# A change to a kernel

A Trainium2 kernel in raw Bass. Each change is traced through the code before it is run; then its result is given, and at the end why.

## The inputs

From the reference program:

~~~python
kernel_name = 'mk_prb_d1_jaxref_r2_6c33f7'
_drawn_inputs = setup_inputs
def setup_inputs(seed: int=0):
    np.random.seed(seed)
    _w = jnp.asarray
    def _L0_attn_setup():
        import jax, jax.numpy as jnp
        import numpy as np
        def _parallel_scan_affine(log_a, b):
            T = log_a.shape[1]
            la, bv = (log_a, b)
            stride = 1
            while stride < T:
                la_prev = jnp.roll(la, stride, axis=1).at[:, :stride, :].set(0.0)
                bv_prev = jnp.roll(bv, stride, axis=1).at[:, :stride, :].set(0.0)
                bv = jnp.exp(la) * bv_prev + bv
                la = la + la_prev
                stride *= 2
            return bv
        key = jax.random.key(seed)
        kx, kwz, kwh = jax.random.split(key, 3)
        B, T, D = (4, 2048, 512)
        x = jax.random.normal(kx, (B, T, D), dtype=jnp.float32)
        Wz = jax.random.normal(kwz, (D, D), dtype=jnp.float32) * 0.02
        bz = jnp.zeros((D,), dtype=jnp.float32)
        Wh = jax.random.normal(kwh, (D, D), dtype=jnp.float32) * 0.02
        bh = jnp.zeros((D,), dtype=jnp.float32)
        return {'x': x, 'Wz': Wz, 'bz': bz, 'Wh': Wh, 'bh': bh}
    _L0_attn_in = _L0_attn_setup()
    def _L0_ffn_setup():
        import jax, jax.numpy as jnp
        import numpy as np
        FEATURES = 512
        D_IN = 512
        def fp8_gemm_optimized(x, input_scale, kernel, kernel_scale):
            s_in = input_scale[0]
            s_k = kernel_scale[0]
            x_q = (x.astype(jnp.float32) / s_in).astype(jnp.float8_e4m3fn)
            k_q = (kernel.astype(jnp.float32) / s_k).astype(jnp.float8_e4m3fn)
            y = jnp.dot(x_q.astype(jnp.float32), k_q.astype(jnp.float32), preferred_element_type=jnp.float32)
            return y * (s_in * s_k)
        key = jax.random.key(seed)
        kx, kk, kb = jax.random.split(key, 3)
        x = jax.random.normal(kx, (4, 4096, D_IN), dtype=jnp.float32)
        limit = np.sqrt(6.0 / (D_IN + FEATURES)).astype(np.float32)
        kernel = jax.random.uniform(kk, (D_IN, FEATURES), dtype=jnp.float32, minval=-limit, maxval=limit).astype(jnp.bfloat16)
        input_scale = jnp.ones((1,), dtype=jnp.float32)
        kernel_scale = jnp.ones((1,), dtype=jnp.float32)
        bias = jnp.zeros((FEATURES,), dtype=jnp.bfloat16)
        return {'x': x, 'kernel': kernel, 'input_scale': input_scale, 'kernel_scale': kernel_scale, 'bias': bias}
    _L0_ffn_in = _L0_ffn_setup()
    _d = {'L0_attn_x': _L0_attn_in['x'], 'L0_attn_Wz': _L0_attn_in['Wz'], 'L0_attn_bz': _L0_attn_in['bz'], 'L0_attn_Wh': _L0_attn_in['Wh'], 'L0_attn_bh': _L0_attn_in['bh'], 'L0_ffn_kernel': _L0_ffn_in['kernel'], 'L0_ffn_input_scale': _L0_ffn_in['input_scale'], 'L0_ffn_kernel_scale': _L0_ffn_in['kernel_scale'], 'L0_ffn_bias': _L0_ffn_in['bias']}
    _x0 = _d['L0_attn_x']
    _d['L0_attn_x'] = jax.random.normal(jax.random.fold_in(jax.random.key(seed), 1), (4, 2048, 512), dtype=_x0.dtype)
    del _x0
    return _d
def setup_inputs(seed=0):
    import zlib
    import numpy as np
    out = dict(_drawn_inputs(seed))
    spreads = {'L0_attn_bz': (0.0, 0.8), 'L0_attn_bh': (0.0, 0.1), 'L0_ffn_bias': (0.0, 0.1)}
    factors = {}
    for name, (base, spread) in spreads.items():
        noise = np.random.default_rng([zlib.crc32(name.encode()), seed]).standard_normal(out[name].shape)
        drawn = base * np.exp(spread * noise) if base else spread * noise
        out[name] = jnp.asarray(drawn.astype(out[name].dtype))
    for name, factor in factors.items():
        out[name] = (out[name] * factor).astype(out[name].dtype)
    return out
~~~

## The kernel

This version passes the check below. Parts that the changes do not touch are left out, as marked.

~~~python
from contextlib import ExitStack
import concourse.bass as bass
from concourse import mybir
from concourse.alu_op_type import AluOpType as ALU
ACT = mybir.ActivationFunctionType
AX_X = mybir.AxisListType.X
F32, F16, BF16 = mybir.dt.float32, mybir.dt.float16, mybir.dt.bfloat16
F8, U32, I32 = mybir.dt.float8e4, mybir.dt.uint32, mybir.dt.int32
P = 128
EPS = 1e-5
A_EPS = 1e-8
XN_SCALE = 2.0 ** 10
W_TOP = 2.0 ** 14
W_LEAST = 2.0 ** -40
EXPONENT = 0x7F800000
E4M3_LEAST = 2.0 ** -6
E4M3_ROUND = 1.5 * 2.0 ** 20
E4M3_OVER = 7.33e35
SAFE_S_IN_SQUARED = 2.0 ** -6
def later(value):
    return not isinstance(value, int) or value > 0
def gated_scan_kernel(nc, x_in, wz_in, bz_in, wh_in, bh_in, kern_in, s_in_in, s_k_in, bias_in, out):
    B, SEQ, D = x_in.shape
    E = wz_in.shape[0]
    GT = 512
    TT = GT // P
    KB = D // P
    EB = E // P
    G = B * SEQ // GT
    CHUNKS = SEQ // GT
    XR = B
# ... lines 32 to 37 stand in the diff
        def ps(name, shape, dt):
            return ctx.enter_context(nc.psum_tensor(name, shape, dt))
        def sem(name):
            return ctx.enter_context(nc.semaphore(name))
        x = sb("x_ring", [P, XR, TT, D], F32)
        wnat = sb("w_natural", [P, 2, EB, D], F32)
        kern = sb("kern", [P, KB, E], BF16)
        gate_rows = sb("gate_rows", [2 * EB, P], F32)
        bias_row16 = sb("bias_row16", [EB, P], BF16)
        bias_row = sb("bias_row", [EB, P], F32)
# ... lines 48 to 53 stand in the diff
        s_product = sb("s_product", [P, 1], F32)
        s_scaled = sb("s_scaled", [P, 2], F32)
        s_inverse = sb("s_inverse", [P, 2], F32)
        row_sum = sb("row_sum", [P, 2, EB], F32)
        row_pow = sb("row_pow", [P, 2, EB], F32)
        row_low = sb("row_low", [P, 2, EB], F32)
        row_inv = sb("row_inv", [P, 2, EB], F32)
        unscale = sb("unscale", [P, 2, EB], F32)
        bh_part = sb("bh_part", [P, EB], F32)
        bh_scaled = sb("bh_scaled", [P, EB], F32)
        w_hi = sb("w_hi", [P, 2, KB, E], F16)
        w_lo = sb("w_lo", [P, 2, KB, E], F16)
        kq = sb("kq", [P, EB, KB, P], BF16)
        kv = sb("kv", [P, EB, KB, P], F32)
        km = sb("km", [P, EB, KB, P], F32)
        qv = sb("qv", [P, D], F32)
        qm = sb("qm", [P, D], F32)
        qt = sb("qt", [P, D], F32)
        qr = sb("qr", [P, D], F32)
        stats = sb("stats", [P, 4, 6], F32)
        moments = sb("moments", [P, 4, 2], F32)
# ... lines 75 to 79 left out
        n_hi = sb("n_hi", [P, 2, TT, D], F16)
        n_lo = sb("n_lo", [P, 2, TT, D], F16)
        n_q = sb("n_q", [P, 2, TT, D], BF16)
        n_bf = sb("n_bf", [P, 2, D], BF16)
        n_f8 = sb("n_f8", [P, 2, D], F8)
        x_hi = sb("x_hi", [P, 2, TT, KB, P], F16)
        x_lo = sb("x_lo", [P, 2, TT, KB, P], F16)
        x_q = sb("x_q", [P, 2, TT, KB, P], BF16)
        z = sb("z", [P, 2, GT], F32)
        one_minus_z = sb("one_minus_z", [P, 2, GT], F32)
        a = sb("a", [P, 2, GT], F32)
        b = sb("b", [P, 2, GT], F32)
        h = sb("h", [P, 2, GT], F32)
        h_last = sb("h_last", [P, B, EB], F32)
        y_bf = sb("y_bf", [P, 2, GT], BF16)
        y_biased = sb("y_biased", [P, 2, GT], BF16)
        hy = sb("hy", [P, 2, GT], F32)
        out_sb = sb("out_sb", [P, 2, TT, E], F32)
        pz = ps("pz", [P, TT, P], F32)
        ph = ps("ph", [P, 2, TT, P], F32)
        py = ps("py", [P, TT, P], F32)
        po = ps("po", [P, 2, TT, P], F32)
# ... lines 102 to 114 stand in the diff
        row_sums_ready = sem("row_sums_ready")
        w_scaled = sem("w_scaled")
        w_turned = sem("w_turned")
        w_hi_ready = sem("w_hi_ready")
        w_lo_ready = sem("w_lo_ready")
        bias_row_ready = sem("bias_row_ready")
        cols_turned = sem("cols_turned")
        cols_ready = sem("cols_ready")
        bh_ready = sem("bh_ready")
        kv_ready = sem("kv_ready")
        km_chain = sem("km_chain")
        km_ready = sem("km_ready")
        kq_chain = sem("kq_chain")
        kq_ready = sem("kq_ready")
        x_rounding = sem("x_rounding")
        sp_waited = sem("sp_waited")
        pool_waited = sem("pool_waited")
        dve_waited = sem("dve_waited")
        stats_done = sem("stats_done")
        moments_done = sem("moments_done")
        rstd_chain = sem("rstd_chain")
        shift_ready = sem("shift_ready")
        xn_ready = sem("xn_ready")
        n_bf_ready = sem("n_bf_ready")
        n_lo_ready = sem("n_lo_ready")
        n_bf_used = sem("n_bf_used")
        n_q_ready = sem("n_q_ready")
# ... lines 142 to 147 left out
        b_ready = sem("b_ready")
        h_ready = sem("h_ready")
        h_last_ready = sem("h_last_ready")
        y_ready = sem("y_ready")
        y_biased_ready = sem("y_biased_ready")
        hy_ready = sem("hy_ready")
        turned_back = sem("turned_back")
        out_ready = sem("out_ready")
        def bits(ap):
            return ap.bitcast(U32)
        def flat(ap):
            return ap.rearrange("p t c -> p (t c)")
        HEAD = 2
        ROUNDS = (G - HEAD) // B
        def all_groups(eng, group):
            for g in range(HEAD):
                group(g, g % B, g // B)
            with eng.Fori(0, ROUNDS) as c:
                for j in range(HEAD, HEAD + B):
                    group(c * B + j, j % B, c + j // B)
            for g in range(HEAD + ROUNDS * B, G):
# ... lines 169 to 174 stand in the diff
            return out[r, bass.ds(q * GT, GT), :].rearrange("(t p) d -> p t d", p=P)
        block = ctx.enter_context(nc.Block())
# ... lines 177 to 190 stand in the diff
                if later(g * EB - EB):
                    sp.wait_ge(ph_done, g * EB - EB)
                sp.sem_inc(sp_waited, 1)
                sp.dma_start_transpose(x_hi[:, i].rearrange("p t k c -> p (t k) c"), flat(n_hi[:, i])).then_inc(hi_turned[i], 16)
                sp.dma_start_transpose(x_lo[:, i].rearrange("p t k c -> p (t k) c"), flat(n_lo[:, i])).then_inc(lo_turned[i], 16)
                sp.wait_ge(n_q_ready, g * TT + TT)
                sp.sem_inc(sp_waited, 1)
                if later(g * EB - EB):
                    sp.wait_ge(py_done, g * EB - EB)
                sp.sem_inc(sp_waited, 1)
                sp.dma_start_transpose(x_q[:, i].rearrange("p t k c -> p (t k) c"), flat(n_q[:, i])).then_inc(q_turned[i], 16)
            def store(g, r, q):
# ... lines 203 to 209 stand in the diff
            def group(g, r, q):
                if later(g - 1) and there(g + 2, G):
                    sp.dma_start(x[:, (r + 2) % XR], x_rows((r + 2) % XR, q + (r + 2) // XR)).then_inc(
                        x_loaded[(r + 2) % XR], 16)
                if later(g):
                    if r:
                        store(g - 1, r - 1, q)
                    else:
                        store(g - 1, XR - 1, q - 1)
# ... lines 219 to 227 stand in the diff
            nc.gpsimd.memset(minus_half[:], -0.5).then_inc(consts_ready, 1)
            nc.gpsimd.memset(h_last[:], 0.0).then_inc(consts_ready, 1)
            pool.wait_ge(consts_ready, 3)
            nc.gpsimd.affine_select(out=ident[:], in_=ident[:], compare_op=ALU.not_equal, fill=1.0, base=0,
                                    pattern=[[-1, P]], channel_multiplier=1).then_inc(consts_ready, 1)
            def scale_of_tile(t, i):
                pool.wait_ge(moments_done, t + 1)
                if later(t - 3):
                    pool.wait_ge(xn_ready, t - 3)
                pool.sem_inc(pool_waited, 1)
                nc.gpsimd.tensor_scalar(var_eps[:, i:i + 1], moments[:, i, 1:2], XN_SCALE ** -2, EPS * XN_SCALE ** -2,
                                        ALU.mult, ALU.add).then_inc(rstd_chain, 1)
                pool.wait_ge(rstd_chain, t * 3 + 1)
                nc.gpsimd.tensor_tensor(rstd[:, i:i + 1], var_eps[:, i:i + 1], minus_half[:], ALU.pow).then_inc(rstd_chain, 1)
                pool.wait_ge(rstd_chain, t * 3 + 2)
                nc.gpsimd.tensor_tensor(mean_rstd[:, i:i + 1], moments[:, i, 0:1], rstd[:, i:i + 1],
                                        ALU.mult).then_inc(rstd_chain, 1)
                pool.wait_ge(rstd_chain, t * 3 + 3)
                pool.sem_inc(pool_waited, 1)
                nc.gpsimd.tensor_scalar(shift[:, i:i + 1], mean_rstd[:, i:i + 1], -1.0, 0.0,
                                        ALU.mult, ALU.add).then_inc(shift_ready, 1)
            def round_kernel(eb):
                pool.wait_ge(km_ready, eb + 1)
                nc.gpsimd.tensor_tensor(kv[:, eb], kv[:, eb], km[:, eb], ALU.add).then_inc(kq_chain, 1)
                pool.wait_ge(kq_chain, eb * 3 + 1)
                nc.gpsimd.tensor_tensor(kv[:, eb], kv[:, eb], km[:, eb], ALU.subtract).then_inc(kq_chain, 1)
                pool.wait_ge(kq_chain, eb * 3 + 2)
                nc.gpsimd.tensor_scalar(km[:, eb], kv[:, eb], E4M3_OVER, 0.0, ALU.mult, ALU.mult).then_inc(kq_chain, 1)
                pool.wait_ge(kq_chain, eb * 3 + 3)
# ... lines 257 to 286 stand in the diff
                    act.wait_ge(n_lo_ready, t - 3)
                nc.scalar.activation(xn[:, i], x[:, xslot, i], ACT.Identity, scale=rstd[:, i:i + 1],
                                     bias=shift[:, i:i + 1]).then_inc(xn_ready, 1)
            def high_parts(t, i, slot, turns):
# ... lines 291 to 302 stand in the diff
                for w in range(2):
                    act.wait_ge(w_turned, 2 * eb + w + 1)
                    nc.scalar.activation(w_hi[:, w, :, eb * P:(eb + 1) * P], pw[:, w], ACT.Copy).then_inc(w_hi_ready, 1)
            def scale_kernel(eb):
# ... lines 307 to 335 stand in the diff
                    else:
# ... lines 337 to 357 stand in the diff
                    nc.scalar.activation(y_bf[:, eb % 2], flat(py[:]), ACT.Copy, scale=s_product[:]).then_inc(y_ready, 1)
            all_groups(act, group)
        @block.vector
        def _(dve):
            v = nc.vector
            count = [0]
            def chain(ins):
                count[0] += 1
                ins.then_inc(setup, 1)
                dve.wait_ge(setup, count[0])
            def tile_stats(t, i, xslot):
                v.bn_stats(stats[:, i], x[:, xslot, i]).then_inc(stats_done, 1)
            def tile_moments(t, i):
                dve.wait_ge(stats_done, t + 1)
                if later(t - 3):
                    dve.wait_ge(shift_ready, t - 3)
                dve.sem_inc(dve_waited, 1)
                v.bn_aggr(moments[:, i], stats[:, i]).then_inc(moments_done, 1)
            def scale_w(eb):
                dve.wait_ge(row_sums_ready, 2 * eb + 2)
                chain(v.tensor_scalar(bits(row_pow[:, :, eb]), bits(row_sum[:, :, eb]), EXPONENT, None, ALU.bitwise_and))
                chain(v.tensor_scalar(row_low[:, :, eb], row_pow[:, :, eb], W_LEAST, None, ALU.max))
                chain(v.reciprocal(row_inv[:, :, eb], row_low[:, :, eb]))
                for w in range(2):
                    v.tensor_scalar(wnat[:, w, eb], wnat[:, w, eb], row_inv[:, w, eb:eb + 1], W_TOP,
                                    ALU.mult, ALU.mult).then_inc(w_scaled, 1)
                v.tensor_scalar(unscale[:, :, eb], row_low[:, :, eb], 1.0 / (W_TOP * XN_SCALE), None, ALU.mult)
            def split_w_lo(eb):
                for w in range(2):
                    cut = slice(eb * P, (eb + 1) * P)
                    dve.wait_ge(w_hi_ready, 2 * eb + w + 1)
                    v.tensor_tensor(w_lo[:, w, :, cut], pw[:, w], w_hi[:, w, :, cut], ALU.subtract).then_inc(w_lo_ready, 1)
            def scale_bh(eb):
                chain(v.tensor_tensor(bh_part[:, eb:eb + 1], cols[:, EB + eb:EB + eb + 1], row_inv[:, 1, eb:eb + 1],
                                      ALU.mult))
                v.tensor_scalar(bh_scaled[:, eb:eb + 1], bh_part[:, eb:eb + 1], W_TOP * XN_SCALE, None,
                                ALU.mult).then_inc(bh_ready, 1)
            def kernel_power(eb):
                dve.wait_ge(kv_ready, eb + 1)
                v.tensor_scalar(bits(km[:, eb]), bits(kv[:, eb]), EXPONENT, None, ALU.bitwise_and).then_inc(km_chain, 1)
                dve.wait_ge(km_chain, eb + 1)
                v.tensor_scalar(km[:, eb], km[:, eb], E4M3_LEAST, E4M3_ROUND, ALU.max, ALU.mult).then_inc(km_ready, 1)
            ROUNDING = 6
            def round_e4m3(dst, src, inverse, base):
                v.tensor_scalar(qv[:], src, inverse, None, ALU.mult).then_inc(x_rounding, 1)
                dve.wait_ge(x_rounding, base + 1)
                v.tensor_scalar(bits(qm[:]), bits(qv[:]), EXPONENT, None, ALU.bitwise_and).then_inc(x_rounding, 1)
                dve.wait_ge(x_rounding, base + 2)
                v.tensor_scalar(qt[:], qm[:], E4M3_LEAST, E4M3_ROUND, ALU.max, ALU.mult).then_inc(x_rounding, 1)
                dve.wait_ge(x_rounding, base + 3)
                v.tensor_tensor(qr[:], qv[:], qt[:], ALU.add).then_inc(x_rounding, 1)
                dve.wait_ge(x_rounding, base + 4)
                v.tensor_tensor(qm[:], qr[:], qt[:], ALU.subtract).then_inc(x_rounding, 1)
                dve.wait_ge(x_rounding, base + 5)
                v.tensor_scalar(qv[:], qm[:], E4M3_OVER, 0.0, ALU.mult, ALU.mult).then_inc(x_rounding, 1)
# ... lines 413 to 447 stand in the diff
            v.reciprocal(s_inverse[:], s_scaled[:])
# ... lines 449 to 472 stand in the diff
                    dve.wait_ge(stored[r % 2], (q * 2 + r // 2) * 16)
                cut = slice(eb * P, (eb + 1) * P)
                v.tensor_tensor(out_sb[:, r % 2, :, cut], x[:, r, :, cut], po[:, eb % 2], ALU.add).then_inc(out_ready, 1)
# ... lines 476 to 483 stand in the diff
                    dve.wait_ge(z_ready, s + 1)
                    if not later(g):
# ... lines 486 to 496 stand in the diff
                        elif r:
                            add_x(s - 1, EB - 1, r - 1, q)
                        else:
                            add_x(s - 1, EB - 1, B - 1, q - 1)
                    dve.wait_ge(a_ready, s + 1)
                    dve.wait_ge(b_ready, s + 1)
                    if later(s - 3):
# ... lines 504 to 510 stand in the diff
                                    ALU.add).then_inc(y_biased_ready, 1)
                    dve.wait_ge(h_ready, s + 1)
                    dve.wait_ge(y_biased_ready, s + 1)
                    if later(s - 1):
                        dve.wait_ge(turned_back, s - 1)
# ... lines 516 to 528 stand in the diff
        @block.tensor
        def _(pe):
            def turn_w(eb):
                for w in range(2):
                    pe.wait_ge(w_scaled, 2 * eb + w + 1)
                    if eb:
                        pe.wait_ge(w_lo_ready, 2 * eb + w - 1)
                    for kb in range(KB):
                        last = pe.transpose(pw[:, w, kb], wnat[:, w, eb, kb * P:(kb + 1) * P], ident[:])
                    last.then_inc(w_turned, 1)
            def project(dst, w, eb, slot, turns):
                cut = slice(eb * P, (eb + 1) * P)
                if turns is not None:
                    pe.wait_ge(hi_turned[slot], turns * 16)
                for kb in range(KB):
                    pe.matmul(dst, w_hi[:, w, kb, cut], x_hi[:, slot, :, kb], start=(kb == 0), stop=False)
# ... lines 545 to 550 stand in the diff
            def turn_back(s, eb):
                pe.wait_ge(hy_ready, s + 1)
                if later(s - 1):
                    pe.wait_ge(out_ready, s - 1)
                for t in range(TT):
# ... lines 556 to 567 stand in the diff
                    s = g * EB + eb
                    turns = 2 * q + r // 2 + 1 if eb == 0 else None
# ... lines 570 to 579 stand in the diff
                    if later(s):
                        turn_back(s - 1, (eb - 1) % 4)
                        pe.wait_ge(y_ready, s)
                    else:
                        pe.wait_ge(cols_ready, 1)
                    if not later(g):
                        pe.wait_ge(kq_ready, eb + 1)
                    if eb == 0:
                        pe.wait_ge(q_turned[slot], turns * 16)
                    for kb in range(KB):
                        last = pe.matmul(py[:], kq[:, eb, kb], x_q[:, slot, :, kb], start=(kb == 0), stop=(kb == KB - 1))
                    last.then_inc(py_done, 1)
            all_groups(pe, group)
            turn_back(STEPS - 1, EB - 1)
_INS = ['L0_attn_x', 'L0_attn_Wz', 'L0_attn_bz', 'L0_attn_Wh', 'L0_attn_bh', 'L0_ffn_kernel',
        'L0_ffn_input_scale', 'L0_ffn_kernel_scale', 'L0_ffn_bias']
def kernel(**inputs):
    import numpy as _np
    import concourse.bacc as _bacc
    from concourse import mybir as _mybir
    from concourse.bass_utils import run_bass_kernel_spmd as _run
# ... lines 601 to 611 left out
~~~

## The check

Each version is built for the chip and then run in the instruction-level simulator with its race detector on. The run must end, and the outputs must be finite and agree with the reference within bounds. A version can fail by a data race, a semaphore race, a deadlock, NaN or inf, wrong values, a read of memory that it has not written, or a refusal by the build. The simulator fills memory that was never written with NaN and refuses most reads of bytes that still belong to an earlier tile. The race detector takes semaphore waits and drains, with what follows from them, as order. Queue order serves between TensorE's matmuls and transposes, except in the row-tile case below; on another engine it does not order a compute instruction's write after an earlier compute instruction's read, whatever the distance. It also counts as data races, when nothing orders them, two engines on one PSUM bank and 32-partition quadrant, reads included; two matmuls from different row tiles of one tiling mode into one bank and quadrant; and two Pool instructions in which different Q7 cores both read or both write the same 16 partitions, the cores being counted from each operand's start partition. A wait on an engine's compute instruction covers its earlier compute instructions. Most reads of SBUF or PSUM bytes last written under another tensor's name are refused, padding included.

## Change 1, to the kernel above

~~~diff
--- before.py
+++ after.py
@@ -32,6 +32,8 @@
     TILES, STEPS = TT * G, EB * G
     assert B == 4 and TT == 4 and KB == 4 and EB == 4 and G == 16 and CHUNKS == 4
     STATS_AHEAD, SPLIT_AHEAD = 7, 6
+    FIRST_STATS = [[TT + 1, TT + 2], [TT + 3, TT + 4], [TT + 5], [TT + 6]]
+    FIRST_SPLIT = [[TT, TT + 1], [TT + 2, TT + 3], [TT + 4], [TT + 5]]
     with ExitStack() as ctx:
         def sb(name, shape, dt):
             return ctx.enter_context(nc.sbuf_tensor(name, shape, dt))
@@ -48,6 +50,7 @@
         scales = sb("scales", [P, 2], F32)
         ident = sb("ident", [P, P], F32)
         minus_half = sb("minus_half", [P, 1], F32)
+        unused = sb("unused", [P, 1], F32)
         cols = sb("cols", [P, 3 * EB], F32)
         s_square = sb("s_square", [P, 1], F32)
         is_safe = sb("is_safe", [P, 1], I32)
@@ -102,13 +105,17 @@
         pw = ps("pw", [P, 2, KB, P], F32)
         x_loaded = [sem(f"x_loaded{i}") for i in range(XR)]
         x0_loaded = [sem(f"x0_loaded{i}") for i in range(TT)]
-        w_loaded = [[sem(f"w{w}_first"), sem(f"w{w}_rest")] for w in range(2)]
+        w_loaded = [[sem(f"w{w}_loaded{i}") for i in range(3)] for w in range(2)]
         kern_loaded = sem("kern_loaded")
-        small_loaded = sem("small_loaded")
+        scales_loaded = sem("scales_loaded")
+        rows_loaded = sem("rows_loaded")
         hi_turned = [sem(f"hi_turned{i}") for i in range(2)]
         lo_turned = [sem(f"lo_turned{i}") for i in range(2)]
         q_turned = [sem(f"q_turned{i}") for i in range(2)]
+        first_hi_turned = sem("first_hi_turned")
+        first_lo_turned = sem("first_lo_turned")
         stored = [sem(f"stored{i}") for i in range(2)]
+        last_stored = [sem(f"last_stored{i}") for i in range(EB)]
         consts_ready = sem("consts_ready")
         setup = sem("setup")
         scales_ready = sem("scales_ready")
@@ -169,6 +176,13 @@
                 group(g, g % B, g // B)
         def there(n, end):
             return not isinstance(n, int) or n < end
+        def tiles_at(g, r, q, eb, ahead, first):
+            if not later(g):
+                return [(t, t % TT, t // TT % B, t // TT // B) for t in first[eb]]
+            if not there(g * EB + eb + ahead, TILES):
+                return []
+            after = (eb + ahead) // TT
+            return [(g * EB + eb + ahead, (eb + ahead) % TT, (r + after) % B, q + (r + after) // B)]
         def x_rows(r, q):
             return x_in[r, bass.ds(q * GT, GT), :].rearrange("(t p) d -> p t d", p=P)
         def out_rows(r, q):
@@ -177,14 +191,22 @@
         @block.sync
         def _(sp):
             w_dram = [w.rearrange("(b p) d -> p b d", p=P) for w in (wz_in, wh_in)]
-            for t in range(TT):
+            def load_x0(t):
                 sp.dma_start(x[:, 0, t], x_in[0, t * P:(t + 1) * P, :]).then_inc(x0_loaded[t], 16)
-            for w in range(2):
-                sp.dma_start(wnat[:, w, 0:1], w_dram[w][:, 0:1]).then_inc(w_loaded[w][0], 16)
+            def load_w(part, blocks):
+                for w in range(2):
+                    sp.dma_start(wnat[:, w, blocks], w_dram[w][:, blocks]).then_inc(w_loaded[w][part], 16)
+            for t in range(TT - 1):
+                load_x0(t)
+            load_w(0, slice(0, 1))
+            load_x0(TT - 1)
             sp.dma_start(kern[:], kern_in.rearrange("(k p) e -> p k e", p=P)).then_inc(kern_loaded, 16)
+            load_w(1, slice(1, 2))
+            sp.dma_start(gate_rows[0:EB], bz_in.rearrange("(b p) -> b p", p=P)).then_inc(rows_loaded, 16)
+            sp.dma_start(gate_rows[EB:2 * EB], bh_in.rearrange("(b p) -> b p", p=P)).then_inc(rows_loaded, 16)
+            sp.dma_start(bias_row16[:], bias_in.rearrange("(b p) -> b p", p=P)).then_inc(rows_loaded, 16)
             sp.dma_start(x[:, 1], x_rows(1, 0)).then_inc(x_loaded[1], 16)
-            for w in range(2):
-                sp.dma_start(wnat[:, w, 1:EB], w_dram[w][:, 1:EB]).then_inc(w_loaded[w][1], 16)
+            load_w(2, slice(2, EB))
             def turn_group(g, i):
                 sp.wait_ge(n_lo_ready, g * TT + TT)
                 sp.sem_inc(sp_waited, 1)
@@ -203,7 +225,17 @@
                 sp.wait_ge(out_ready, g * EB + EB)
                 sp.sem_inc(sp_waited, 1)
                 sp.dma_start(out_rows(r, q), out_sb[:, r % 2]).then_inc(stored[r % 2], 16)
-            turn_group(0, 0)
+            pair = TT // 2
+            sp.wait_ge(n_bf_ready, pair)
+            sp.dma_start_transpose(x_hi[:, 0, 0:pair].rearrange("p t k c -> p (t k) c"), flat(n_hi[:, 0, 0:pair])).then_inc(first_hi_turned, 16)
+            sp.wait_ge(n_lo_ready, pair)
+            sp.dma_start_transpose(x_lo[:, 0, 0:pair].rearrange("p t k c -> p (t k) c"), flat(n_lo[:, 0, 0:pair])).then_inc(first_lo_turned, 16)
+            sp.wait_ge(n_bf_ready, TT)
+            sp.dma_start_transpose(x_hi[:, 0, pair:TT].rearrange("p t k c -> p (t k) c"), flat(n_hi[:, 0, pair:TT])).then_inc(hi_turned[0], 16)
+            sp.wait_ge(n_lo_ready, TT)
+            sp.dma_start_transpose(x_lo[:, 0, pair:TT].rearrange("p t k c -> p (t k) c"), flat(n_lo[:, 0, pair:TT])).then_inc(lo_turned[0], 16)
+            sp.wait_ge(n_q_ready, TT)
+            sp.dma_start_transpose(x_q[:, 0].rearrange("p t k c -> p (t k) c"), flat(n_q[:, 0])).then_inc(q_turned[0], 16)
             for r in range(2, XR):
                 sp.dma_start(x[:, r], x_rows(r, 0)).then_inc(x_loaded[r], 16)
             turn_group(1, 1)
@@ -219,9 +251,16 @@
                     if there(g + 1, G):
                         turn_group(g + 1, (r + 1) % 2)
             all_groups(sp, group)
-            store(G - 1, (G - 1) % B, (G - 1) // B)
-            for i in range(2):
-                sp.wait_ge(stored[i], 16 * (G // 2))
+            last = G - 1
+            for eb in range(EB):
+                cut = slice(eb * P, (eb + 1) * P)
+                sp.wait_ge(out_ready, last * EB + eb + 1)
+                sp.dma_start(out_rows(last % B, last // B)[:, :, cut], out_sb[:, last % 2, :, cut]).then_inc(
+                    last_stored[eb], 16)
+            sp.wait_ge(stored[0], 16 * (G // 2))
+            sp.wait_ge(stored[1], 16 * (G // 2 - 1))
+            for eb in range(EB):
+                sp.wait_ge(last_stored[eb], 16)
         @block.gpsimd
         def _(pool):
             nc.gpsimd.memset(ident[:], 0.0).then_inc(consts_ready, 1)
@@ -257,30 +296,31 @@
                 nc.gpsimd.tensor_tensor(kq[:, eb], kv[:, eb], km[:, eb], ALU.add).then_inc(kq_ready, 1)
             for t in range(TT):
                 scale_of_tile(t, t)
+            scale_of_tile(TT, 0)
             round_kernel(0)
-            for t in range(TT, STATS_AHEAD):
-                scale_of_tile(t, t % 4)
             def group(g, r, q):
                 for eb in range(EB):
                     s = g * EB + eb
+                    tiles = tiles_at(g, r, q, eb, STATS_AHEAD, FIRST_STATS)
+                    if len(tiles) == 2:
+                        scale_of_tile(*tiles[0][:2])
                     pool.wait_ge(one_minus_z_ready, s + 1)
                     if later(s - 1):
                         pool.wait_ge(h_ready, s - 1)
                     pool.sem_inc(pool_waited, 1)
                     nc.gpsimd.tensor_scalar(a[:, eb % 2], one_minus_z[:, eb % 2], 1.0, A_EPS,
                                             ALU.mult, ALU.add).then_inc(a_ready, 1)
-                    if there(s + STATS_AHEAD, TILES):
-                        scale_of_tile(s + STATS_AHEAD, (eb + STATS_AHEAD) % 4)
+                    for t, i, _, _ in tiles[-1:]:
+                        scale_of_tile(t, i)
                     if not later(g) and eb + 1 < EB:
                         round_kernel(eb + 1)
             all_groups(pool, group)
         @block.scalar
         def _(act):
-            act.dma_start(scales[:, 0:1], s_in_in.rearrange("(a b) -> a b", a=1).to_broadcast([P, 1])).then_inc(small_loaded, 16)
-            act.dma_start(scales[:, 1:2], s_k_in.rearrange("(a b) -> a b", a=1).to_broadcast([P, 1])).then_inc(small_loaded, 16)
-            act.dma_start(gate_rows[0:EB], bz_in.rearrange("(b p) -> b p", p=P)).then_inc(small_loaded, 16)
-            act.dma_start(gate_rows[EB:2 * EB], bh_in.rearrange("(b p) -> b p", p=P)).then_inc(small_loaded, 16)
-            act.dma_start(bias_row16[:], bias_in.rearrange("(b p) -> b p", p=P)).then_inc(small_loaded, 16)
+            act.dma_start(scales[:, 0:1], s_in_in.rearrange("(a b) -> a b", a=1).to_broadcast([P, 1])).then_inc(scales_loaded, 16)
+            act.dma_start(scales[:, 1:2], s_k_in.rearrange("(a b) -> a b", a=1).to_broadcast([P, 1])).then_inc(scales_loaded, 16)
+            act.wait_ge(consts_ready, 3)
+            nc.scalar.activation(unused[:], minus_half[:], ACT.Sigmoid)
             def normalise(t, i, xslot):
                 act.wait_ge(shift_ready, t + 1)
                 if later(t - 3):
@@ -291,12 +331,17 @@
                 act.wait_ge(xn_ready, t + 1)
                 if i == 0 and later(turns):
                     act.wait_ge(hi_turned[slot], turns * 16)
+                    if slot == 0 and not later(turns - 1):
+                        act.wait_ge(first_hi_turned, 16)
                 nc.scalar.activation(n_hi[:, slot, i], xn[:, i], ACT.Copy)
                 if later(t - 1):
                     act.wait_ge(n_bf_used, t - 1)
                 nc.scalar.activation(n_bf[:, i % 2], xn[:, i], ACT.Copy).then_inc(n_bf_ready, 1)
-            def sum_rows(w, eb):
-                act.wait_ge(w_loaded[w][min(eb, 1)], 16)
+            def sum_rows(eb):
+                for w in range(2):
+                    sum_row_block(w, eb)
+            def sum_row_block(w, eb):
+                act.wait_ge(w_loaded[w][min(eb, 2)], 16)
                 nc.scalar.activation(out_sb[:, w, eb], wnat[:, w, eb], ACT.Abs,
                                      accum_out=row_sum[:, w, eb:eb + 1]).then_inc(row_sums_ready, 1)
             def split_w(eb):
@@ -307,29 +352,27 @@
                 nc.scalar.activation(kv[:, eb], kern[:, :, eb * P:(eb + 1) * P], ACT.Copy,
                                      scale=s_inverse[:, 1:2]).then_inc(kv_ready, 1)
             normalise(0, 0, 0)
+            high_parts(0, 0, 0, 0)
             normalise(1, 1, 0)
-            high_parts(0, 0, 0, 0)
+            sum_rows(0)
+            high_parts(1, 1, 0, 0)
             normalise(2, 2, 0)
-            high_parts(1, 1, 0, 0)
+            high_parts(2, 2, 0, 0)
             normalise(3, 3, 0)
-            high_parts(2, 2, 0, 0)
-            sum_rows(0, 0)
-            sum_rows(1, 0)
+            split_w(0)
             high_parts(3, 3, 0, 0)
             act.wait_ge(scales_ready, 1)
             act.wait_ge(kern_loaded, 16)
             scale_kernel(0)
-            split_w(0)
-            for eb in range(1, EB):
-                for w in range(2):
-                    sum_rows(w, eb)
-            scale_kernel(1)
-            for t in range(TT, SPLIT_AHEAD):
-                normalise(t, t % 4, 1)
-                high_parts(t, t % 4, 1, 0)
+            sum_rows(1)
             def group(g, r, q):
                 for eb in range(EB):
                     s = g * EB + eb
+                    tiles = tiles_at(g, r, q, eb, SPLIT_AHEAD, FIRST_SPLIT)
+                    if len(tiles) == 2:
+                        (t, i, tr, tq), tiles = tiles[0], tiles[1:]
+                        normalise(t, i, tr)
+                        high_parts(t, i, tr % 2, 2 * tq + tr // 2)
                     act.wait_ge(pz_done, s + 1)
                     if later(s - 1):
                         act.wait_ge(b_ready, s - 1)
@@ -337,21 +380,21 @@
                         act.wait_ge(cols_ready, 1)
                     nc.scalar.activation(z[:, eb % 2], flat(pz[:]), ACT.Sigmoid, scale=unscale[:, 0, eb:eb + 1],
                                          bias=cols[:, eb:eb + 1]).then_inc(z_ready, 1)
-                    if not later(g) and eb + 1 < EB:
-                        split_w(eb + 1)
-                    t = s + SPLIT_AHEAD
-                    i, ahead = (eb + SPLIT_AHEAD) % 4, (eb + SPLIT_AHEAD) // 4
-                    if there(t, TILES):
-                        normalise(t, i, (r + ahead) % XR)
+                    for t, i, tr, tq in tiles:
+                        normalise(t, i, tr)
                     act.wait_ge(z_ready, s + 1)
                     if later(s - 1):
                         act.wait_ge(a_ready, s - 1)
                     nc.scalar.activation(one_minus_z[:, eb % 2], z[:, eb % 2], ACT.Identity, scale=-1.0,
                                          bias=1.0).then_inc(one_minus_z_ready, 1)
-                    if there(t, TILES):
-                        high_parts(t, i, (r + ahead) % 2, 2 * q + (r + ahead) // 2)
-                    if not later(g) and eb + 2 < EB:
-                        scale_kernel(eb + 2)
+                    if not later(g) and eb + 1 < EB:
+                        split_w(eb + 1)
+                    for t, i, tr, tq in tiles:
+                        high_parts(t, i, tr % 2, 2 * tq + tr // 2)
+                    if not later(g) and eb + 1 < EB:
+                        scale_kernel(eb + 1)
+                        if eb + 2 < EB:
+                            sum_rows(eb + 2)
                     act.wait_ge(py_done, s + 1)
                     if later(s - 1):
                         act.wait_ge(y_biased_ready, s - 1)
@@ -413,35 +456,39 @@
                 dve.wait_ge(x_rounding, base + 6)
                 return v.tensor_tensor(dst, qm[:], qv[:], ALU.add)
             def low_part(t, i, slot, turns):
-                dve.wait_ge(n_bf_ready, t + 1)
                 if i == 0 and later(turns):
                     dve.wait_ge(lo_turned[slot], turns * 16)
+                    if slot == 0 and not later(turns - 1):
+                        dve.wait_ge(first_lo_turned, 16)
                 v.tensor_tensor(n_lo[:, slot, i], xn[:, i], n_hi[:, slot, i], ALU.subtract).then_inc(n_lo_ready, 1)
-            def quantise(t, i, slot, turns, safe):
+            def prepare(t, i, slot, turns):
                 with dve.If(safe == 1):
+                    dve.wait_ge(n_bf_ready, t + 1)
                     if later(t - 1):
                         dve.wait_ge(n_q_ready, t - 1)
-                        dve.sem_inc(dve_waited, 1)
+                    dve.sem_inc(dve_waited, 1)
                     v.tensor_scalar(n_f8[:, i % 2], n_bf[:, i % 2], s_inverse[:, 0:1], None, ALU.mult,
                                     saturate=False).then_inc(n_bf_used, 1)
+                    low_part(t, i, slot, turns)
                     dve.wait_ge(n_bf_used, t + 1)
                     if i == 0 and later(turns):
                         dve.wait_ge(q_turned[slot], turns * 16)
                     dve.sem_inc(dve_waited, 1)
                     v.tensor_copy(n_q[:, slot, i], n_f8[:, i % 2]).then_inc(n_q_ready, 1)
                 with dve.Else():
+                    dve.wait_ge(n_bf_ready, t + 1)
+                    low_part(t, i, slot, turns)
                     if i == 0 and later(turns):
                         dve.wait_ge(q_turned[slot], turns * 16)
                     last = round_e4m3(n_q[:, slot, i], n_bf[:, i % 2], s_inverse[:, 0:1], t * ROUNDING)
                     last.then_inc(n_bf_used, 1)
                     dve.wait_ge(n_bf_used, t + 1)
                     dve.sem_inc(n_q_ready, 1)
-            for t in range(TT):
+            for t in range(2):
                 dve.wait_ge(x0_loaded[t], 16)
                 tile_stats(t, t, 0)
                 tile_moments(t, t)
-            dve.wait_ge(small_loaded, 5 * 16)
-            v.tensor_copy(bias_row[:], bias_row16[:]).then_inc(bias_row_ready, 1)
+            dve.wait_ge(scales_loaded, 2 * 16)
             v.tensor_scalar(s_scaled[:, 0:1], scales[:, 0:1], XN_SCALE, None, ALU.mult)
             v.tensor_tensor(s_square[:], scales[:, 0:1], scales[:, 0:1], ALU.mult)
             chain(v.tensor_copy(s_scaled[:, 1:2], scales[:, 1:2]))
@@ -449,24 +496,27 @@
             v.tensor_tensor(s_product[:], scales[:, 0:1], scales[:, 1:2], ALU.mult).then_inc(scales_ready, 1)
             chain(v.tensor_scalar(is_safe[:], s_square[:], SAFE_S_IN_SQUARED, None, ALU.is_ge))
             safe = v.value_load(is_safe[0:1, 0:1], min_val=0, max_val=1)
-            for t in range(TT):
-                low_part(t, t, 0, 0)
-                quantise(t, t, 0, 0, safe)
+            for t in range(2, TT):
+                dve.wait_ge(x0_loaded[t], 16)
+                tile_stats(t, t, 0)
+                tile_moments(t, t)
+            prepare(0, 0, 0, 0)
             scale_w(0)
-            kernel_power(0)
+            prepare(1, 1, 0, 0)
+            dve.wait_ge(rows_loaded, 3 * 16)
+            v.tensor_copy(bias_row[:], bias_row16[:]).then_inc(bias_row_ready, 1)
+            prepare(2, 2, 0, 0)
+            split_w_lo(0)
             dve.wait_ge(cols_turned, 1)
             v.tensor_copy(cols[:], flat(py[:])[:, 0:3 * EB]).then_inc(cols_ready, 1)
-            split_w_lo(0)
+            dve.wait_ge(x_loaded[1], 16)
+            tile_stats(TT, 0, 1)
+            tile_moments(TT, 0)
+            prepare(3, 3, 0, 0)
+            kernel_power(0)
             dve.wait_ge(cols_ready, 1)
             scale_bh(0)
             scale_w(1)
-            dve.wait_ge(x_loaded[1], 16)
-            for t in range(TT, STATS_AHEAD):
-                tile_stats(t, t % 4, 1)
-                tile_moments(t, t % 4)
-            for t in range(TT, SPLIT_AHEAD):
-                low_part(t, t % 4, 1, 0)
-                quantise(t, t % 4, 1, 0, safe)
             def add_x(s, eb, r, q):
                 dve.wait_ge(turned_back, s + 1)
                 if eb == 0 and later(q * 2 + r // 2):
@@ -476,8 +526,16 @@
             def group(g, r, q):
                 for eb in range(EB):
                     s = g * EB + eb
+                    to_measure = tiles_at(g, r, q, eb, STATS_AHEAD, FIRST_STATS)
+                    to_split = tiles_at(g, r, q, eb, SPLIT_AHEAD, FIRST_SPLIT)
+                    if len(to_split) == 2:
+                        (t, i, tr, tq), to_split = to_split[0], to_split[1:]
+                        prepare(t, i, tr % 2, 2 * tq + tr // 2)
+                    if len(to_measure) == 2:
+                        (t, i, tr, tq), to_measure = to_measure[0], to_measure[1:]
+                        tile_stats(t, i, tr)
+                        tile_moments(t, i)
                     if not later(g) and eb + 1 < EB:
-                        kernel_power(eb + 1)
                         split_w_lo(eb + 1)
                         scale_bh(eb + 1)
                     dve.wait_ge(ph_done, s + 1)
@@ -486,11 +544,10 @@
                         dve.wait_ge(bh_ready, eb + 1)
                     v.scalar_tensor_tensor(b[:, eb % 2], flat(ph[:, eb % 2]), bh_scaled[:, eb:eb + 1], z[:, eb % 2],
                                            ALU.add, ALU.mult).then_inc(b_ready, 1)
-                    t, i, ahead = s + STATS_AHEAD, (eb + STATS_AHEAD) % 4, (eb + STATS_AHEAD) // 4
-                    if there(t, TILES):
+                    for t, i, tr, tq in to_measure:
                         if i == 0:
-                            dve.wait_ge(x_loaded[(r + ahead) % XR], (q + (r + ahead) // XR + 1 - FIRST[(r + ahead) % XR]) * 16)
-                        tile_stats(t, i, (r + ahead) % XR)
+                            dve.wait_ge(x_loaded[tr], (tq + 1 - FIRST[tr]) * 16)
+                        tile_stats(t, i, tr)
                     if later(s):
                         if eb:
                             add_x(s - 1, eb - 1, r, q)
@@ -504,7 +561,7 @@
                         dve.wait_ge(h_last_ready, s - 3)
                     v.tensor_tensor_scan(h[:, eb % 2], a[:, eb % 2], b[:, eb % 2], h_last[:, r, eb:eb + 1],
                                          ALU.mult, ALU.add).then_inc(h_ready, 1)
-                    if there(t, TILES):
+                    for t, i, tr, tq in to_measure:
                         tile_moments(t, i)
                     dve.wait_ge(y_ready, s + 1)
                     v.tensor_scalar(y_biased[:, eb % 2], y_bf[:, eb % 2], cols[:, 2 * EB + eb:2 * EB + eb + 1], None,
@@ -516,13 +573,12 @@
                     v.scalar_tensor_tensor(hy[:, eb % 2], h[:, eb % 2], unscale[:, 1, eb:eb + 1],
                                            y_biased[:, eb % 2], ALU.mult, ALU.add).then_inc(hy_ready, 1)
                     v.tensor_copy(h_last[:, r, eb:eb + 1], h[:, eb % 2, GT - 1:GT]).then_inc(h_last_ready, 1)
-                    if not later(g) and eb + 2 < EB:
-                        scale_w(eb + 2)
-                    t, i, ahead = s + SPLIT_AHEAD, (eb + SPLIT_AHEAD) % 4, (eb + SPLIT_AHEAD) // 4
-                    if there(t, TILES):
-                        slot, turns = (r + ahead) % 2, 2 * q + (r + ahead) // 2
-                        low_part(t, i, slot, turns)
-                        quantise(t, i, slot, turns, safe)
+                    if not later(g) and eb + 1 < EB:
+                        if eb + 2 < EB:
+                            scale_w(eb + 2)
+                        kernel_power(eb + 1)
+                    for t, i, tr, tq in to_split:
+                        prepare(t, i, tr % 2, 2 * tq + tr // 2)
             FIRST = [1] + [0] * (XR - 1)
             all_groups(dve, group)
             add_x(STEPS - 1, EB - 1, (G - 1) % B, (G - 1) // B)
@@ -545,6 +601,8 @@
                     pe.matmul(dst, w_lo[:, w, kb, cut], x_hi[:, slot, :, kb], start=False, stop=False)
                 if turns is not None:
                     pe.wait_ge(lo_turned[slot], turns * 16)
+                    if slot == 0 and not later(turns - 1):
+                        pe.wait_ge(first_lo_turned, 16)
                 for kb in range(KB):
                     last = pe.matmul(dst, w_hi[:, w, kb, cut], x_lo[:, slot, :, kb], start=False, stop=(kb == KB - 1))
                 return last
@@ -556,12 +614,12 @@
                     last = pe.transpose(po[:, eb % 2, t], hy[:, eb % 2, t * P:(t + 1) * P], ident[:])
                 last.then_inc(turned_back, 1)
             pe.wait_ge(consts_ready, 4)
-            pe.wait_ge(small_loaded, 5 * 16)
+            turn_w(0)
+            pe.wait_ge(rows_loaded, 3 * 16)
             small = flat(py[:])
             pe.transpose(small[:, 0:2 * EB], gate_rows[:], ident[0:2 * EB, 0:2 * EB])
             pe.wait_ge(bias_row_ready, 1)
             pe.transpose(small[:, 2 * EB:3 * EB], bias_row[:], ident[0:EB, 0:EB]).then_inc(cols_turned, 1)
-            turn_w(0)
             def group(g, r, q):
                 slot = r % 2
                 for eb in range(EB):
@@ -570,10 +628,14 @@
                     if later(s):
                         pe.wait_ge(z_ready, s)
                     if not later(g):
-                        pe.wait_ge(w_lo_ready, 2 * eb + 2)
+                        pe.wait_ge(w_lo_ready, 2 * eb + 1)
+                        if eb == 0:
+                            pe.wait_ge(first_hi_turned, 16)
                     project(pz[:], 0, eb, slot, turns).then_inc(pz_done, 1)
                     if not later(g) and eb + 1 < EB:
                         turn_w(eb + 1)
+                    if not later(g):
+                        pe.wait_ge(w_lo_ready, 2 * eb + 2)
                     if later(s - 1):
                         pe.wait_ge(b_ready, s - 1)
                     project(ph[:, eb % 2], 1, eb, slot, None).then_inc(ph_done, 1)
~~~

### Trace

1. Hunks in order.
- Tables `FIRST_STATS`, `FIRST_SPLIT`; new `unused` tile; semaphores split (`w_loaded` into three, `scales_loaded`, `rows_loaded`, `first_hi_turned`, `first_lo_turned`, `last_stored`).
- `tiles_at` lists tiles for each step.
- SP: weight blocks load as 0, 1 and 2:4; group 0 is transposed in pairs; the last store is cut in four.
- Pool: tile 4 moves early, tiles 5 to 10 move into group 0.
- ACT: Sigmoid warm-up; `sum_rows(eb)` does both weights and moves partly into group 0; `split_w`, `scale_kernel` move.
- DVE: `prepare` joins `low_part` and `quantise`; prologue reordered; `kernel_power`, `scale_w` move inside steps.
- PE: `turn_w(0)` goes first; `w_lo_ready` is waited per half; first-transpose waits are added.

2. Loads. `rows_loaded` is waited at `3 * 16` after exactly three DMAs and `scales_loaded` at `2 * 16` after two, so all increments are required. `w_loaded[w][min(eb, 2)]` maps eb 0, 1, 2, 3 to parts 0, 1, 2, 2, which matches `slice(0, 1)`, `slice(1, 2)`, `slice(2, EB)`. The warm-up reads `minus_half` after `act.wait_ge(consts_ready, 3)`; the fourth increment comes only after Pool's own wait for 3, so the three are the memsets. `unused` is written and never read.

3. Does the prologue stall? ACT runs `high_parts(0)`, `normalise(1)`, `sum_rows(0)` (row_sums 2), `high_parts(1)`. `high_parts(2)` needs `n_bf_used` 1 from `prepare(0)`, which needs only `n_bf_ready` 1. `scale_w(0)` needs row sums 2. PE `turn_w(0)` then gives `w_turned` 2, ACT `split_w(0)` gives `w_hi_ready` 2, and `high_parts(3)` needs `n_bf_used` 2 from `prepare(1)`, issued before `split_w_lo(0)`. `cols_turned` needs `bias_row_ready`, issued before `prepare(2)`. `scale_w(1)` needs row sums 4 from `sum_rows(1)`, after `scale_kernel(0)`. Everything advances.

4. Pair transposes. `n_bf_ready` 2 stands on an ACT instruction after the `n_hi` writes of tiles 0 and 1, and a wait on a compute instruction covers earlier compute instructions of that engine. `n_lo_ready` 2 serves the low pair. PE waits `first_hi_turned` and `hi_turned[0]` before matmuls that read all four tiles, and both low semaphores before the `x_lo` matmuls. All transposes come from SP, one stream in the sense of the Trainium skill's DMA page, so its rule about two transposing streams is not touched. For reuse of slot 0, turns is 1 and `not later(turns - 1)` adds the first semaphore on ACT and DVE.

5. Group 0, eb 0. ACT splits tile 4 (`n_bf_used` 3 from `prepare(2)`), waits `pz_done` 1, writes z, and normalises tile 5 with shift 6. Pool's `scale_of_tile(5, 1)` precedes its `one_minus_z_ready` wait, and DVE measures tile 5 before `split_w_lo(1)`. That split needs `w_hi_ready` 3 and 4, from ACT's `split_w(1)` after `one_minus_z`. PE's `turn_w(1)` needs `w_scaled` 4 and `w_lo_ready` 1 and 2, all already produced. No cycle at this step.

6. `pw` halves: `pw[:, 0]` is KB * P * 4 = 2048 bytes, one bank. `turn_w(1)` rewrites half 0 after `w_lo_ready` 1, when DVE has finished reading it; ACT's read is earlier, through `w_hi_ready`. `unscale[:, 0, 1]` is written by `scale_w(1)` before `split_w_lo(1)`, whose increment PE awaits before `pz_done` 2, so ACT's read at eb 1 is ordered.

7. What scratch does the moved row sum use? The line is `nc.scalar.activation(out_sb[:, w, eb], wnat[:, w, eb], ACT.Abs, accum_out=...)`. It writes 512 columns of `out_sb` at slot w, tile eb. Before the change all four blocks ran before the groups. Now `sum_rows(eb + 2)` runs inside group 0: block 2 at eb 0, block 3 at eb 1. `out_sb` is also the result buffer, so each needs an order against `add_x`.

8. Block 2, at eb 0: ACT issues it before `y_bf` of step 0, so `y_ready` 1 covers it. DVE waits `y_ready` 1, produces `hy`, PE turns it back, and `add_x(0)` waits `turned_back` 1. Ordered.

9. Block 3, at eb 1. ACT writes `out_sb[:, 0, 3, 0:512]` and `out_sb[:, 1, 3, 0:512]` after `scale_kernel(2)` and before `py_done` 2. DVE at s = 1 runs `add_x(0, 0, 0, 0)`, writing `out_sb[:, 0, :, 0:128]`, tile 3 included. They overlap in slot 0, tile 3, columns 0:128.

10. Does `add_x(0)` wait on anything after block 3? Its own wait is `turned_back` 1; the `stored` wait is skipped at q = 0, r = 0. PE reaches `turn_back(0, 0)` after `w_lo_ready` 4, `turn_w(2)` and `ph` of step 1. `turn_w(2)` needs `w_scaled` 6, from `scale_w(2)`, which needs row sums 6, block 2 only. DVE earlier in eb 1 waits `w_hi_ready` 5 and 6, and ACT's `split_w(2)` precedes block 3. The wait for row sums 8 is in `scale_w(3)`, at the end of eb 1, behind `add_x(0)`. Nothing places block 3 first.

11. Does block 3 wait on anything after `add_x(0)`? ACT at eb 1 passes `pz_done` 2, `z_ready` 2, `w_turned` 5 and 6, shift 7 and 8, `n_bf_used` 5 and 6, and part 2 of the weights. `n_bf_used` 6 comes from `prepare(5)` at the end of eb 0. Shift 8 comes from Pool's tile 7, whose moments DVE computes before `add_x(0)`. None follows `add_x(0)`. The two writes are unordered; where ACT is later, absolute weights also replace results of the first output group.

12. Is there an earlier stop? At eb 1 tile 6 needs shift 7, issued by Pool after a(0); `prepare(6)` needs `n_bf_ready` 7, which ACT gives before waiting `pz_done` 2. `kernel_power(1)` has `kv_ready` 2 from ACT's eb 0. Step 1 is therefore reached.

13. The final store waits `out_ready` 61 to 64 per column block, each with its own semaphore; `stored[1]` expects 7 stores, groups 1 to 13. That count fits slot 1 without the last group. No fault here.

14. Weighing: the prologue, the pair transposes and the final stores close. The scratch write of row-sum block 3 into `out_sb` against `add_x(0)` is unordered on every schedule and comes in step 1 of group 0, ahead of any comparison of values. The forecast is a data race, with wrong values only a possible later effect.

Verdict before the run: it fails with a data race (chance of passing: 4 in 100).

### Result

The version failed with a data race.

~~~text
RaceCondition: Single-core race (core 0)
WRITE(out_sb) without proper synchronization with prior op WRITE(out_sb) which is Activation instruction #48, but this WRITE is only synchronized with Activation instructions through #44.
Prior Instruction I-1144 : ACT Activation wait:S[w0_loaded2]>=16 out=[dt.float32@out_sb_set+1536:[[4096, 128], [1, 512]], dt.float32@row_sum_set+3:[[8, 128], [1, 1]]] in=[dt.float32@w_natural_set+1536:[[4096, 128], [1, 512]], 0, 1, 0] func=ActivationFunctionType.Abs  update:S[row_sums_ready]++1
Current Instruction I-2068 : DVE TensorTensor wait:S[turned_back]>=1 out=[dt.float32@out_sb_set:[[4096, 128], [512, 4], [1, 128]]] in=[dt.float32@x_ring_set:[[8192, 128], [512, 4], [1, 128]], dt.float32@po_set:[[1024, 128], [1, 512]]] op=AluOpType.add  update:S[out_ready]++1
~~~

## Trying a fix

Steps 9 to 11 found this fault. I-1144 is ACT's block 3 row sum for weight 0, out_sb offset 1536; I-2068 is `add_x(0)`, which is synchronized with Activation instructions only through #44. DVE needs `row_sums_ready` at 8 there; waiting keeps the new placement.

~~~diff
--- before.py
+++ after.py
@@ -551,4 +551,6 @@
                     if later(s):
                         if eb:
+                            if not later(g) and eb == 1:
+                                dve.wait_ge(row_sums_ready, 2 * EB)
                             add_x(s - 1, eb - 1, r, q)
                         elif r:
~~~

The eighth row sum covers both block 3 writes, so every `add_x` follows them. The risk is a deadlock, but ACT reaches those sums using `pz_done` 2, `w_turned` 6, shift 8 and `n_bf_used` 6, all supplied before DVE's new wait. `scale_w(3)` already waits for the same count. The semaphore is never reset and ends at 8. The remaining doubt is a second fault hidden behind this race in the reordered first group. Chance of passing: 84 in 100.

The patched version passed the check.

The run confirms that the wait orders block 3 before `add_x(0)` and that step 1 does not deadlock; the patched version was not run on a chip. It cures the race, but 8 is one count more than needed: weight 0's sum is the seventh, and weight 1's lies in slot 1, written first by the result of step 4, after `scale_w(3)`. The extra count gives up overlapping `add_x(0)` with weight 1's sum of block 3.

## Why change 1 failed

The check supplies the rule: writes of the same bytes from different engines need an order, which semaphore waits and drains, with what follows from them, can give. In the first kernel every `sum_rows` ran before ACT's first z, so DVE's wait for `z_ready` in step 0 covered the scratch writes.

A chip could be harmed too, since the Trainium skill's architecture page says engines run in parallel and unsynchronised access is a real hazard. A late ACT write would leave absolute weights in the first group's output (not run).

The trace in hindsight. Step 1 is wrong in two details that nothing later used. On Pool only tiles 5 and 6 move into group 0, since the first kernel already handled 7 to 10 there. On DVE `scale_w(eb + 2)` does not move: it keeps its place in the steps. Steps 7, 9, 10 and 11 decided the case and hold. Step 8's cover for block 2 through `y_ready` 1 holds as well.

The result shows that the run reached step 1 of group 0, as step 12 held. The patched version, which adds only one DVE wait, settles for the simulator the doubts closed in steps 3 to 6 and 13. The trace named no second fault, and none showed.

To carry over. When an instruction whose main output is only scratch is moved, list the real uses of that buffer, and check that each one on the same bytes is still ordered against the scratch write in its new place.
